# A change to a kernel

A Trainium2 kernel in Tile for eight cores. Each change is traced through the code before it is run; then its result is given, and at the end why.

## The inputs

From the reference program:

~~~python
kernel_name = 'mk_seq_preln_d1_jaxref_r8_647397'
~~~

The reference program's inputs, by name, type and shape, before any split over the cores:

~~~text
L0_attn_x: bfloat16 [1, 2048, 128]
L0_attn_W_in: bfloat16 [2564, 128]
L0_attn_dw_weight: bfloat16 [256, 4]
L0_attn_dw_bias: bfloat16 [256]
L0_attn_W_out: bfloat16 [128, 256]
L0_attn_skip: bfloat16 [256]
L0_attn_dt_bias: bfloat16 [4]
L0_attn_theta_raw: bfloat16 [4, 128]
L0_attn_k_raw: bfloat16 [4, 128]
L0_ffn_router_w: bfloat16 [128, 8]
L0_ffn_router_b: bfloat16 [8]
L0_ffn_sw1: bfloat16 [128, 256]
L0_ffn_sb1: bfloat16 [256]
L0_ffn_sw2: bfloat16 [256, 128]
L0_ffn_sb2: bfloat16 [128]
L0_ffn_rw1: bfloat16 [8, 128, 256]
L0_ffn_rb1: bfloat16 [8, 256]
L0_ffn_rw2: bfloat16 [8, 256, 128]
L0_ffn_rb2: bfloat16 [8, 128]
~~~

## The kernel

This version passes the check below. Parts that the changes do not touch are left out, as marked.

~~~python
import numpy as np
import ml_dtypes
import concourse.bass as bass
from concourse import mybir
BF = mybir.dt.bfloat16
H = mybir.dt.float16
F32 = mybir.dt.float32
AF = mybir.ActivationFunctionType
OP = mybir.AluOpType
HB = 0.2
DT_MIN, DT_MAX = 0.0001, 0.1
K_MAX = 0.5
LN_EPS = 1e-5
L2_EPS = 1e-8
NT = 16
NC = 32
NG = 4
# ... lines 18 to 29 left out
    c2, half, tau = t // 64, (t // 32) % 2, t % 32
    blk = (c2[:, None] == c2[None, :]) & (half[:, None] == half[None, :])
    tri = np.where(half[None, :] == 0, t[:, None] >= t[None, :], t[:, None] <= t[None, :]) & blk
    selr = np.zeros((128, 32))
    selr[t, np.where(half == 1, tau, 31 - tau)] = 1
    selm = np.zeros((128, 2, 2))
    selm[t, half, c2] = 1
# ... lines 37 to 39 left out
    mk16 = (t[:, None] % 16 == np.arange(16)[None, :])
    selc = np.zeros((128, 12))
    selc[32, [0, 2, 5, 6, 8]] = [1, -1, 1, 1, -1]
    selc[0, [1, 3, 4, 7, 9]] = [1, -1, -1, 1, -1]
# ... lines 44 to 47 left out
def kernel(tc, ins, outs):
    nc = tc.nc
    V, S, P, T = nc.vector, nc.scalar, nc.gpsimd, nc.tensor
# ... lines 51 to 57 left out
    with tc.sbuf_pool(name="sb", bufs=1) as sb, \
            tc.sbuf_pool(name="wk", bufs=2) as wk, \
            tc.tile_pool(name="pmm", bufs=3, space=bass.MemoryType.PSUM) as pmm, \
            tc.tile_pool(name="pe_", bufs=2, space=bass.MemoryType.PSUM) as pe_, \
            tc.tile_pool(name="pz", bufs=2, space=bass.MemoryType.PSUM) as pz, \
            tc.tile_pool(name="po", bufs=1, space=bass.MemoryType.PSUM) as po:
        def mm_tile(shape, dt=F32, nm="mm"):
            return pmm.tile(shape, dt, tag="mm", name=nm)
        def sc_tile(shape, dt=F32, nm="sc"):
            return pe_.tile(shape, dt, tag="e", name=nm)
        def z_tile(shape, dt=F32, nm="z"):
            return pz.tile(shape, dt, tag="z", name=nm)
        def o_tile(shape, dt=F32, nm="o"):
            return po.tile(shape, dt, tag="o", name=nm)
        def tsc(eng, o, a, s1, op0=OP.mult, s2=None, op1=None):
            if s2 is None:
                eng.tensor_scalar(out=o, in0=a, scalar1=s1, scalar2=None, op0=op0)
            else:
                eng.tensor_scalar(out=o, in0=a, scalar1=s1, scalar2=s2, op0=op0, op1=op1)
        def tt(eng, o, a, b, op=OP.mult):
            eng.tensor_tensor(out=o, in0=a, in1=b, op=op)
        def stt(eng, o, a, s, b, op0=OP.mult, op1=OP.add):
            eng.scalar_tensor_tensor(out=o, in0=a, scalar=s, in1=b, op0=op0, op1=op1)
# ... lines 81 to 85 left out
        wdt = sb.tile([128, 1], BF, name="wdt")
# ... lines 87 to 90 left out
        idb = cb[:, :]
# ... lines 92 to 96 left out
        P.dma_start(out=tk[:, 0, :], in_=g["theta_raw"][0].partition_broadcast(128))
        P.dma_start(out=tk[:, 1, :], in_=g["k_raw"][0].partition_broadcast(128))
# ... lines 99 to 104 left out
        selr = cf[:, 0:32]
        selm = cf[:, 32:36].rearrange("p (a b) -> p a b", a=2)
        ee = cf[:, 36:100]
        mk16 = cf[:, 100:116]
        idf = cf[:, 116:244]
        selc = cf[:, 244:256]
        idh = ch[:, 0:128]
        cmask = ch[:, 128:256]
        trih = ch[:, 256:384]
        eeh = ch[:, 384:448]
        id64 = ch[0:64, 0:64]
# ... lines 116 to 118 left out
        wxn = sb.tile([64, 128], BF, name="wxn")
        P.dma_start(out=wxn[:], in_=W[bass.ds(256 + head * 64, 64), :])
        wbc = sb.tile([128, 4, 128], BF, name="wbc")
        P.dma_start(out=wbc[:], in_=W[bass.ds(516 + head * 512, 512), :].rearrange("(g n) d -> n g d", n=128))
        dww = sb.tile([64, 4], BF, name="dww")
        nc.sync.dma_start(out=dww[:], in_=g["dw_weight"][:, :])
        spid = nc.sync.partition_id()
        shead = spid // 2
        snh = spid % 2
        wn = sb.tile([64, 4, 128], BF, name="wn")
        for gi in range(4):
            nc.sync.dma_start(out=wn[:, gi, :], in_=W[bass.ds(516 + shead * 512 + snh * 64 + gi * 128, 64), :])
        dwb = sb.tile([1, 64], BF, name="dwb")
        nc.sync.dma_start(out=dwb[:], in_=g["dw_bias"][:].unsqueeze(0))
        skb = sb.tile([128, 64], BF, name="skb")
        nc.sync.dma_start(out=skb[:], in_=g["skip"][:].partition_broadcast(128))
        wzn = sb.tile([128, 2, 128], BF, name="wzn")
        nc.sync.dma_start(out=wzn[:], in_=W[0:256, :].rearrange("(k p) d -> p k d", p=128))
        won = sb.tile([128, 256], BF, name="won")
        nc.sync.dma_start(out=won[:], in_=g["W_out"][:, :])
        ones = sb.tile([128, 128], BF, name="ones")
        V.memset(ones[:], 1.0)
        ebase = sb.tile([128, 8], F32, name="ebase")
        V.memset(ebase[:], float(np.e))
        nhalf = sb.tile([128, 2], F32, name="nhalf")
        V.memset(nhalf[:], -0.5)
        XT = sb.tile([128, 4 + 2048], H, name="XT")
        V.memset(XT[:, 0:4], 0.0)
        E = sb.tile([64, 33, 33], F32, name="E")
        V.memset(E[:], 0.0)
        V.memset(E[:, :, 0:1], 1.0)
        FSf = [sb.tile([128, 8, 68], H, name=f"FSf{i}") for i in range(NG)]
        FSg = [sb.tile([128, 8, 68], H, name=f"FSg{i}") for i in range(NG)]
        for i in range(NG):
# ... lines 153 to 160 stand in the diff
        V.memset(FG[:, 1, 1:2], -HB)
        cc = sb.tile([128, 7], F32, name="cc")
        dt2 = sb.tile([128, 2, 4, NT], H, name="dt2")
        dsq = sb.tile([128, NT], F32, name="dsq")
        ek = sb.tile([128, 2, 64], F32, name="ek")
        akr = sb.tile([128, 64], F32, name="akr")
        akh = sb.tile([128, 64], H, name="akh")
        RR = sb.tile([128, NT, 64], H, name="RR")
        cps = z_tile([128, 8], F32, "cps")
        dps = z_tile([128, 16], F32, "dps")
        xr = sb.tile([128, 2048], BF, name="xr")
        def raw(q):
            tp = mm_tile([128, 4, 128], BF, "tr")
            for j in range(4):
                T.transpose(tp[:, j, :], xin[:, 4 * q + j, :], idb)
            S.copy(xr[:, 512 * q:512 * q + 512], tp[:].rearrange("p a b -> p (a b)"))
        def dtmm(q):
            for j in range(4):
                k = 4 * q + j
                T.matmul(dps[:, k:k + 1], xr[:, 128 * k:128 * k + 128], wdt[:], start=True, stop=True)
        st = sb.tile([128, NT, 6], F32, name="st")
        mean = sb.tile([128, NT], F32, name="mean")
        rstd = sb.tile([128, NT], F32, name="rstd")
        nmr = sb.tile([128, NT], F32, name="nmr")
        xn = sb.tile([128, NT, 128], H, name="xn")
        nsw = sb.tile([128, 2], F32, name="nsw")
        lna = sb.tile([128, NT], F32, name="lna")
        lnb = sb.tile([128, NT], F32, name="lnb")
        def lnstat(lo, hi):
            sl = slice(lo, hi)
            me, mo = st[:, sl, 1], st[:, sl, 4]
            ve, vo = st[:, sl, 2], st[:, sl, 5]
            tt(V, lna[:, sl], me, mo, OP.subtract)
            tt(V, lnb[:, sl], ve, vo, OP.add)
            stt(V, lna[:, sl], lna[:, sl], 0.25, lna[:, sl], OP.mult, OP.mult)
            tsc(V, lnb[:, sl], lnb[:, sl], 1.0 / 128, OP.mult, LN_EPS, OP.add)
            tt(V, mean[:, sl], me, mo, OP.add)
            tt(V, lnb[:, sl], lnb[:, sl], lna[:, sl], OP.add)
            tsc(V, mean[:, sl], mean[:, sl], 0.5)
            S.activation(lnb[:, sl], lnb[:, sl], AF.Ln)
            S.activation(rstd[:, sl], lnb[:, sl], AF.Exp, scale=-0.5)
        def xn_act(k):
            S.activation(xn[:, k, :], xin[:, k, :], AF.Identity, scale=rstd[:, k:k + 1], bias=nmr[:, k:k + 1])
        def xn_dve(k):
            tsc(V, xn[:, k, :], xin[:, k, :], mean[:, k:k + 1], OP.subtract, rstd[:, k:k + 1], OP.mult)
        def xt_T(q):
            tp = sc_tile([128, 4, 128], H, "tp")
            for j in range(4):
                T.transpose(tp[:, j, :], xn[:, 4 * q + j, :], idh)
# ... lines 210 to 247 stand in the diff
            m = 1
            while m <= 16:
                eng.tensor_copy(out=tS[:, :, 0], in_=FG[:, :, m])
                tsc(eng, tS[:, 0, 1:2], FG[:, 1, m:m + 1], cnA)
                tsc(eng, tS[:, 1, 1:2], FG[:, 1, m:m + 1], cnk, OP.mult, FG[:, 0, m:m + 1], OP.add)
                tt(eng, tP[:, :, :, 0:m], FG[:, :, 1:m + 1].unsqueeze(1).to_broadcast([128, 2, 2, m]),
# ... lines 254 to 274 stand in the diff
            ([(By, dnk), (Bv, dn1)], [(By, dA)]),
# ... lines 276 to 288 stand in the diff
        scu = sb.tile([128, NT], F32, name="scu")
# ... lines 290 to 295 stand in the diff
        sz = sb.tile([128, 2, 256], H, name="sz")
        b1T = sb.tile([128, 2, 9], F32, name="b1T")
        b1n = sb.tile([9, 256], BF, name="b1n")
        PP = sb.tile([64, 33, 33], H, name="PP")
# ... lines 300 to 357 stand in the diff
            q, i = pairs[x]
            yp = mm_tile([128, 512], F32, "yp")
            T.matmul(yp[:], GR[:, i, :], XT[:, 4 + 512 * q:516 + 512 * q], start=True, stop=True)
            yps[x] = yp
            if x in POOL_EN:
                yc = wk.tile([128, 512], H, name="yc")
                S.copy(yc[:], yp[:])
                yps[x] = yc
        def en_mul(x):
            q, i = pairs[x]
            en = wk.tile([128, 512], H, name="en", bufs=4)
            tt(P if x in POOL_EN else V, en[:], yps[x][:], XT[:, 4 + 512 * q:516 + 512 * q])
            ens[x] = en
        def en_mm(x):
            q, i = pairs[x]
            for j in range(4):
                k = 4 * q + j
                T.matmul(nps[:, i, k:k + 1], ens[x][:, 128 * j:128 * j + 128], ones[:, 0:1], start=True, stop=True, skip_group_check=True)
        def ld(q):
# ... lines 377 to 382 stand in the diff
            for k in ks:
                for h2 in range(2):
# ... lines 385 to 404 stand in the diff
            for k in range(8):
                tk0 = 4 + 128 * (8 * q + k)
# ... lines 407 to 526 stand in the diff
        def emm(lo, hi):
            n = hi - lo
            ept = sc_tile([33, 8, 64], H, "ept")
            for i in range(lo, hi):
                T.transpose(ept[:, i - lo, :], PP[:, i, :], id64)
            S.copy(PTs[:, :, 1, lo - 1:hi - 1], ept[:, 0:n, 32:64].rearrange("p s c -> p c s"))
            S.copy(PTs[:, :, 0, 33 - hi:33 - lo].rearrange("p c s -> p s c")[:, ::-1, :], ept[:, 0:n, 0:32])
# ... lines 534 to 548 stand in the diff
        w2 = sb.tile([128, 9, 2, 128], BF, name="w2")
        nc.sync.dma_start(out=w1[:, 0:8, :], in_=g["f_rw1"].rearrange("e d h -> d e h"))
        nc.sync.dma_start(out=w1[:, 8, :], in_=g["f_sw1"][:, :])
        for hh in range(2):
            nc.sync.dma_start(out=w2[:, 0:8, hh, :], in_=g["f_rw2"][:, hh * 128:hh * 128 + 128, :].rearrange("e h d -> h e d"))
            nc.sync.dma_start(out=w2[:, 8, hh, :], in_=g["f_sw2"][hh * 128:hh * 128 + 128, :])
        nc.sync.dma_start(out=b1n[0:8, :], in_=g["f_rb1"][:, :])
        nc.sync.dma_start(out=b1n[8:9, :], in_=g["f_sb1"][:].unsqueeze(0))
        b2 = sb.tile([8, 128], BF, name="b2")
        nc.sync.dma_start(out=b2[:], in_=g["f_rb2"][:, :])
        b2s = sb.tile([1, 128], BF, name="b2s")
        nc.sync.dma_start(out=b2s[:], in_=g["f_sb2"][:].unsqueeze(0))
        rw = sb.tile([128, 8], BF, name="rw")
# ... lines 562 to 571 stand in the diff
        f2, g2 = ef[:, 0, 0, 1:32], ef[:, 1, 0, 1:32]
        t_ = sb.tile([128, 10, 31], F32, name="t_")
# ... lines 574 to 672 stand in the diff
                    c = 8 * gi + 2 * j + c2
                    if c < NC - 1:
                        T.matmul(kp[64 * c2:64 * c2 + 64, j, :], KTf[:, 128 * j + 64 * c2:128 * j + 64 * c2 + 64], psi(c), start=True, stop=True, skip_group_check=True)
            if gi < NG - 1:
                S.activation(KN[:], kp[:], AF.Copy, scale=1.0 / 16)
# ... lines 678 to 739 stand in the diff
            (recv,) = ccx.sems
            inc = ccx.remote_dma_broadcast_einops(
                REC[:].rearrange("p r k c -> p r (k c)"), O[:].rearrange("p k c -> p (k c)"), remote_sem=recv,
                rearrange="R p (S m) -> S p R m")
# ... lines 744 to 746 left out
        yp = sc_tile([128, 2, 2, 128], H, "ytp")
        yT = sb.tile([128, 2, 256], H, name="yT")
        for k in range(2):
            tt(V, yz[:, k], REC[:, 0:8:2, k, :], REC[:, 1:8:2, k, :], OP.add)
            tt(V, yzf[:, k], yzf[:, k], sz[:, k])
            for i in range(2):
                T.transpose(yp[:, i, k, :], yzf[:, k, 128 * i:128 * i + 128], idh)
        V.tensor_copy(out=yT[:], in_=yp[:].rearrange("p i k t -> p i (k t)"))
        x1 = sb.tile([128, 2, 128], F32, name="x1")
# ... lines 756 to 775 left out
        V.tensor_copy(out=x2T[:], in_=x2p[:].rearrange("p a b -> p (a b)"))
# ... lines 777 to 791 left out
        V.tensor_copy(out=lg[:], in_=rp[:])
        top = sb.tile([128, 2, 8], F32, name="top")
        ex = sb.tile([128, 2, 8], F32, name="ex")
# ... lines 795 to 803 left out
        V.reduce_sum(out=sm[:], in_=ex[:], axis=mybir.AxisListType.X)
        V.reciprocal(out=sm[:], in_=sm[:])
# ... lines 806 to 808 left out
        V.tensor_copy(out=wtb[:], in_=wt[:])
# ... lines 810 to 814 left out
        V.tensor_copy(out=wtT[:], in_=wtp[:])
# ... lines 816 to 844 left out
~~~

## The check

Each version is built for the chip and then run in the instruction-level simulator with its race detector on. The run must end, and the outputs must be finite and agree with the reference within bounds. A version can fail by a data race, a semaphore race, a deadlock, NaN or inf, wrong values, a read of memory that it has not written, or a refusal by the build. The simulator fills memory that was never written with NaN and refuses most reads of bytes that still belong to an earlier tile. Tile gives a tile its slot at its first write; tiles of one tag take their slots in the order in which the code first writes them, while other ready work may be reordered; a deadlock over slots is found when the kernel is built.

## Change 1, to the kernel above

~~~diff
--- before.py
+++ after.py
@@ -153,8 +153,6 @@
             V.memset(FSf[i][:, :, 32:34], 1.0)
             V.memset(FSg[i][:, :, 32:34], 0.0)
         WT = sb.tile([128, 9, 128], H, name="WT")
-        V.memset(WT[:, 6, 0:64], 0.0)
-        V.memset(WT[:, 8, 64:128], 0.0)
         FG = sb.tile([128, 2, 33], F32, name="FG")
         V.memset(FG[:, 0, 0:2], 1.0)
         V.memset(FG[:, 1, 0:1], 0.0)
@@ -210,38 +208,88 @@
             return tp
         def xt_copy(q, tp):
             S.copy(XT[:, 4 + 512 * q:516 + 512 * q], tp[:].rearrange("p a b -> p (a b)"))
+        wnh = sb.tile([64, 4, 128], H, name="wnh")
+        By, Bv, Cy, Cv = (wnh[:, i, :] for i in range(4))
+        wxh = sb.tile([64, 128], H, name="wxh")
+        dwf = sb.tile([64, 4], F32, name="dwf")
+        DG = sb.tile([64, 10, 64], H, name="DG")
+        dwbh = sb.tile([1, 64], BF, name="dwbh")
+        skh = sb.tile([128, 64], F32, name="skh")
+        P.memset(DG[:, 9, :], 0.0)
+        P.tensor_copy(out=wxh[:], in_=wxn[:])
+        P.tensor_copy(out=dwf[:], in_=dww[:])
+        tt(P, DG[:, 5:9, :], id64.unsqueeze(1).to_broadcast([64, 4, 64]), dwf[:].unsqueeze(2).to_broadcast([64, 4, 64]))
         raw(0)
+        T.matmul(cps[:, 6:7], ones[:], wdt[:], start=True, stop=True, skip_group_check=True)
         raw(1)
         S.activation(ek[:], tk[:], AF.Exp, scale=-1.0)
         S.activation(ek[:], ek[:], AF.Ln, bias=1.0)
         for k in range(8):
             V.bn_stats(out=st[:, k, :], in_=xin[:, k, :])
         raw(2)
-        S.activation(ek[:], ek[:], AF.Exp, scale=-1.0)
-        for o in (0, 64):
-            S.activation(akr[o:o + 32, :], ek[o:o + 32, 1, :], AF.Copy, scale=K_MAX)
-            S.activation(akr[o + 32:o + 64, :], ek[o + 32:o + 64, 0, :], AF.Square, scale=float(np.pi))
-        P.tensor_copy(out=akh[:], in_=akr[:])
-        tt(P, akh[64:128, :], akr[64:128, :], akh[64:128, :], OP.subtract)
         for k in range(8, 12):
             V.bn_stats(out=st[:, k, :], in_=xin[:, k, :])
         raw(3)
-        lnstat(0, 8)
-        for q in range(4):
-            dtmm(q)
-        for i in range(2):
-            T.matmul(cps[64 * i:64 * i + 64, 0:6], akr[0:64, :], selc[0:64, 6 * i:6 * i + 6], start=True, stop=True, skip_group_check=True)
-        T.matmul(cps[:, 6:7], ones[:], wdt[:], start=True, stop=True, skip_group_check=True)
         for k in range(12, 16):
             V.bn_stats(out=st[:, k, :], in_=xin[:, k, :])
         S.copy(nsw[:, 1:2], dtb[:])
         S.activation(nsw[:, 0:1], cps[:, 6:7], AF.Copy, scale=-1.0)
-        lnstat(8, 16)
+        lnstat(0, 16)
+        for q in range(4):
+            dtmm(q)
+        S.activation(ek[:], ek[:], AF.Exp, scale=-1.0)
+        dt = sb.tile([128, NT], F32, name="dt")
+        GR = sb.tile([128, 2, 128], H, name="GR")
+        stt(V, dt[:], mean[:], nsw[:, 0:1], dps[:])
+        xn_dve(0)
+        tt(V, dt[:], dt[:], rstd[:])
+        xn_dve(1)
+        tsc(V, dt[:], dt[:], nsw[:, 1:2], OP.add, 20.0, OP.min)
+        S.activation(dt[:], dt[:], AF.Exp)
+        S.activation(dt[:], dt[:], AF.Ln, bias=1.0)
+        stt(V, nmr[:], mean[:], -1.0, rstd[:], OP.mult, OP.mult)
+        xn_dve(2)
+        xn_dve(3)
+        gp = sc_tile([128, 2, 128], F32, "gp")
+        for i in range(2):
+            for j in range(2):
+                T.matmul(gp[:, i, :], wbc[:, 2 * i + j, :], wbc[:, 2 * i + j, :], start=(j == 0), stop=(j == 1))
+        tp0 = xt_T(0)
+        tsc(V, dt[:], dt[:], DT_MIN, OP.max, DT_MAX, OP.min)
+        for o in (0, 64):
+            S.activation(akr[o:o + 32, :], ek[o:o + 32, 1, :], AF.Copy, scale=K_MAX)
+            S.activation(akr[o + 32:o + 64, :], ek[o + 32:o + 64, 0, :], AF.Square, scale=float(np.pi))
+        S.copy(GR[:], gp[:])
+        P.tensor_copy(out=akh[:], in_=akr[:])
+        tt(P, akh[64:128, :], akr[64:128, :], akh[64:128, :], OP.subtract)
+        tt(P, RR[:], akh[:].unsqueeze(1).to_broadcast([128, NT, 64]), mk16.unsqueeze(2).to_broadcast([128, NT, 64]))
+        dl = sb.tile([128, 2, NT, 2], F32, name="dl")
+        xn_dve(4)
+        for hf in range(2):
+            tt(V, dl[:, hf, :, :], dt[:].unsqueeze(2).to_broadcast([128, NT, 2]),
+               selm[:, hf, :].unsqueeze(1).to_broadcast([128, NT, 2]))
+        dcp = z_tile([64, 32], F32, "dcp")
+        T.matmul(dcp[:], dl[:].rearrange("p a b c -> p (a b c)"), selr, start=True, stop=True)
+        for i in range(2):
+            T.matmul(cps[64 * i:64 * i + 64, 0:6], akr[0:64, :], selc[0:64, 6 * i:6 * i + 6], start=True, stop=True, skip_group_check=True)
+        xt_copy(0, tp0)
         S.copy(cc[:, 0:6], cps[:, 0:6])
-        tt(P, RR[:], akh[:].unsqueeze(1).to_broadcast([128, NT, 64]), mk16.unsqueeze(2).to_broadcast([128, NT, 64]))
+        cA, ck, cnA, cnk, ccd, cco = (cc[:, i:i + 1] for i in range(6))
         tsc(P, cc[64:128, 5:6], cc[64:128, 5:6], 0.0, OP.mult, -1.0, OP.add)
-        stt(V, nmr[:], mean[:], -1.0, rstd[:], OP.mult, OP.mult)
-        cA, ck, cnA, cnk, ccd, cco = (cc[:, i:i + 1] for i in range(6))
+        rho = sb.tile([64, 32], F32, name="rho")
+        pf = sb.tile([64, 32], F32, name="pf")
+        om = sb.tile([64, 32], F32, name="om")
+        dth = sb.tile([128, NT], H, name="dth")
+        V.tensor_copy(out=dth[:], in_=dt[:])
+        tt(V, dsq[:], dt[:], dt[:])
+        V.tensor_copy(out=dt2[:, 0, 0, :], in_=dt[:])
+        xn_dve(5)
+        V.tensor_copy(out=dt2[:, 0, 2, :], in_=dsq[:])
+        tsc(V, om[:], dcp[:], -1.0 / HB, OP.mult, 1.0, OP.add)
+        xn_dve(6)
+        V.reciprocal(out=rho[:], in_=om[:])
+        V.tensor_tensor_scan(out=pf[:], data0=om[:], data1=om[:], initial=1.0, op0=OP.mult, op1=OP.bypass)
+        tsc(V, rho[:], rho[:], -1.0, OP.add)
         tS = sb.tile([128, 2, 2], F32, name="tS")
         tP = sb.tile([128, 2, 2, 16], F32, name="tP")
         def tables(eng):
@@ -254,21 +302,8 @@
                    tS[:].unsqueeze(3).to_broadcast([128, 2, 2, m]))
                 tt(eng, FG[:, :, m + 1:2 * m + 1], tP[:, :, 0, 0:m], tP[:, :, 1, 0:m], OP.add)
                 m *= 2
-        wnh = sb.tile([64, 4, 128], H, name="wnh")
-        By, Bv, Cy, Cv = (wnh[:, i, :] for i in range(4))
-        wxh = sb.tile([64, 128], H, name="wxh")
-        dwf = sb.tile([64, 4], F32, name="dwf")
-        DG = sb.tile([64, 9, 64], H, name="DG")
-        dwbh = sb.tile([1, 64], BF, name="dwbh")
-        skh = sb.tile([128, 64], F32, name="skh")
-        A64, nA64, nk64 = cc[0:64, 0:1], cc[0:64, 2:3], cc[0:64, 3:4]
-        P.tensor_copy(out=dwf[:], in_=dww[:])
-        P.tensor_copy(out=wnh[:], in_=wn[:])
-        P.tensor_copy(out=wxh[:], in_=wxn[:])
-        P.tensor_copy(out=dwbh[:], in_=dwb[:])
-        tsc(P, skh[:], skb[:], 0.5)
-        tsc(P, cc[:, 6:7], cc[:, 0:1], cnk)
         dA, dnA, dnk, dnkA, dn1 = (DG[:, i, :] for i in range(5))
+        dz = DG[:, 9, :]
         terms = [
             ([(By, id64)], [(Bv, id64)]),
             ([(Bv, id64)], [(By, dnA), (Bv, dnk)]),
@@ -276,13 +311,11 @@
             ([(Cy, id64)], [(Cv, id64)]),
             ([(Cv, dnA)], [(Cy, id64), (Cv, dnk)]),
             ([(Cy, dnk), (Cv, dA)], [(Cy, dn1)]),
-            ([], [(By, dA)]),
+            ([(By, dz)], [(By, dA)]),
             ([(By, dA)], [(By, dnkA)]),
-            ([(By, dnA)], []),
+            ([(By, dnA)], [(By, dz)]),
         ]
         WXT = sb.tile([128, 4, 64], H, name="WXT")
-        GR = sb.tile([128, 2, 128], H, name="GR")
-        dth = sb.tile([128, NT], H, name="dth")
         XDT = sb.tile([128, 2048], H, name="XDT")
         u = sb.tile([128, NT, 64], H, name="u")
         nrm = sb.tile([128, 2, NT], F32, name="nrm")
@@ -290,6 +323,7 @@
         sku = sb.tile([128, NT, 64], F32, name="sku")
         U = sb.tile([128, NT, 64], H, name="U")
         LD2 = sb.tile([128, NT, 64], H, name="LD2")
+        IVs = [sb.tile([128, 8, 2, 32], H, name=f"IV{i}") for i in range(NG)]
         WZT = sb.tile([128, 256], BF, name="WZT")
         WOT = sb.tile([128, 2, 128], BF, name="WOT")
         XTo = sb.tile([128, 256], H, name="XTo")
@@ -300,58 +334,8 @@
         PTs = sb.tile([33, NC, 2, 32], H, name="PTs")
         TTT = sb.tile([33, 2, 128], H, name="TTT")
         dtT = sb.tile([128, 128], H, name="dtT")
-        def gram():
-            gp = sc_tile([128, 2, 128], F32, "gp")
-            for i in range(2):
-                for j in range(2):
-                    T.matmul(gp[:, i, :], wbc[:, 2 * i + j, :], wbc[:, 2 * i + j, :], start=(j == 0), stop=(j == 1))
-            S.copy(GR[:], gp[:])
-        dt = sb.tile([128, NT], F32, name="dt")
-        stt(V, dt[:], mean[:], nsw[:, 0:1], dps[:])
-        xn_dve(0)
-        xn_dve(1)
-        tt(V, dt[:], dt[:], rstd[:])
-        gram()
-        xn_dve(2)
-        tsc(V, dt[:], dt[:], nsw[:, 1:2], OP.add, 20.0, OP.min)
-        S.activation(dt[:], dt[:], AF.Exp)
-        S.activation(dt[:], dt[:], AF.Ln, bias=1.0)
-        xn_dve(3)
-        tp0 = xt_T(0)
-        for k in range(12, 14):
-            xn_act(k)
-        xt_copy(0, tp0)
-        xn_dve(4)
-        tsc(V, dt[:], dt[:], DT_MIN, OP.max, DT_MAX, OP.min)
-        dl = sb.tile([128, 2, NT, 2], F32, name="dl")
-        xn_dve(5)
-        for hf in range(2):
-            tt(V, dl[:, hf, :, :], dt[:].unsqueeze(2).to_broadcast([128, NT, 2]),
-               selm[:, hf, :].unsqueeze(1).to_broadcast([128, NT, 2]))
-        dcp = z_tile([64, 32], F32, "dcp")
-        T.matmul(dcp[:], dl[:].rearrange("p a b c -> p (a b c)"), selr, start=True, stop=True)
-        rho = sb.tile([64, 32], F32, name="rho")
-        pf = sb.tile([64, 32], F32, name="pf")
-        om = sb.tile([64, 32], F32, name="om")
-        for k in range(14, 16):
-            xn_act(k)
-        V.tensor_copy(out=dth[:], in_=dt[:])
-        tt(V, dsq[:], dt[:], dt[:])
-        V.tensor_copy(out=dt2[:, 0, 0, :], in_=dt[:])
-        V.tensor_copy(out=dt2[:, 0, 2, :], in_=dsq[:])
-        xn_dve(6)
-        tsc(V, om[:], dcp[:], -1.0 / HB, OP.mult, 1.0, OP.add)
-        xn_dve(7)
-        V.reciprocal(out=rho[:], in_=om[:])
-        tp1 = xt_T(1)
-        xt_copy(1, tp1)
-        V.tensor_tensor_scan(out=pf[:], data0=om[:], data1=om[:], initial=1.0, op0=OP.mult, op1=OP.bypass)
-        tsc(V, rho[:], rho[:], -1.0, OP.add)
-        tt(V, dt2[:, 0, 1, :], dt[:], dt2[:, 0, 0, :], OP.subtract)
-        tt(V, dt2[:, 0, 3, :], dsq[:], dt2[:, 0, 2, :], OP.subtract)
-        tables(P)
         nps = o_tile([128, 2, NT], F32, "nps")
-        POOL_EN = (5,)
+        POOL_EN = (1, 3)
         ens, yps = {}, {}
         pairs = [(q, i) for q in range(4) for i in range(2)]
         def yp_mm(x):
@@ -377,6 +361,13 @@
             ldp = mm_tile([128, 4, 64], F32, "ldp")
             T.matmul(ldp[:], dtT[:], RR[:, 4 * q:4 * q + 4, :], start=True, stop=True)
             S.activation(LD2[:, 4 * q:4 * q + 4, :], ldp[:], AF.Ln, bias=1.0)
+        def iv(gi):
+            lp = mm_tile([128, 4, 128], F32, "lp")
+            for j in range(4):
+                k = 4 * gi + j
+                for a in range(2):
+                    T.matmul(lp[64 * a:64 * a + 64, j, :], LD2[:, k, :], trih, start=True, stop=True, skip_group_check=True)
+            S.activation(IVs[gi][:].rearrange("p c a t -> p (c a t)"), lp[:].rearrange("p a b -> p (a b)"), AF.Exp, scale=-1.0)
         def weights(k0):
             ks = list(range(k0, min(k0 + 4, 9)))
             wp = sc_tile([128, 4, 128], F32, "wp")
@@ -385,20 +376,17 @@
                     ts_ = terms[k][h2]
                     for n, (src, dg) in enumerate(ts_):
                         T.matmul(wp[:, k - k0, 64 * h2:64 * h2 + 64], src, dg, start=(n == 0), stop=(n == len(ts_) - 1), skip_group_check=True)
-            if k0 == 0:
-                S.copy(WT[:, 0:4, :], wp[:])
-            elif k0 == 4:
-                S.copy(WT[:, 4:6, :], wp[:, 0:2, :])
-                S.copy(WT[:, 6, 64:128], wp[:, 2, 64:128])
-                S.copy(WT[:, 7, :], wp[:, 3, :])
-            else:
-                S.copy(WT[:, 8, 0:64], wp[:, 0, 0:64])
-        def xdt(q):
+            S.copy(WT[:, k0:k0 + len(ks), :], wp[:, 0:len(ks), :])
+        def xdt(q, eng):
             bc = mm_tile([128, 4, 128], F32, "bc")
             for j in range(4):
                 k = 4 * q + j
                 T.matmul(bc[:, j, :], dth[:, k:k + 1].to_broadcast([128, 128]), idh, start=True, stop=True)
-            return lambda: tt(V, XDT[:, 512 * q:512 * q + 512], bc[:].rearrange("p a b -> p (a b)"), XT[:, 4 + 512 * q:516 + 512 * q])
+            src = bc
+            if eng is P:
+                src = wk.tile([128, 4, 128], H, name="bcs")
+                S.copy(src[:], bc[:])
+            return lambda: tt(eng, XDT[:, 512 * q:512 * q + 512], src[:].rearrange("p a b -> p (a b)"), XT[:, 4 + 512 * q:516 + 512 * q])
         def conv(q):
             up = mm_tile([128, 8, 64], F32, "up")
             T.matmul(up[:], ones[0:1, 0:128], dwbh[:].unsqueeze(1).to_broadcast([1, 8, 64]), start=True, stop=False, skip_group_check=True)
@@ -407,120 +395,144 @@
                 for j in range(4):
                     T.matmul(up[:, k, :], XT[:, tk0 - 3 + j:tk0 - 3 + j + 128], WXT[:, j, :], start=False, stop=(j == 3), skip_group_check=True)
             S.activation(u[:, 8 * q:8 * q + 8, :], up[:], AF.Silu)
+        def umul(q):
+            tt(P, U[:, 8 * q:8 * q + 8], u[:, 8 * q:8 * q + 8], scu[:, 8 * q:8 * q + 8].unsqueeze(2).to_broadcast([128, 8, 64]))
+        def skmul(q):
+            tt(P, sku[:, 8 * q:8 * q + 8], u[:, 8 * q:8 * q + 8], skh[:].unsqueeze(1).to_broadcast([128, 8, 64]))
+        def k_mm(gi):
+            t0 = 512 * gi
+            xs = XT[:, 4 + t0:516 + t0]
+            xds = XDT[:, t0:t0 + 512]
+            xs4 = xs.rearrange("p (c a t) -> p c a t", c=8, a=2)
+            xds4 = xds.rearrange("p (c a t) -> p c a t", c=8, a=2)
+            pa = mm_tile([128, 8, 2, 32], F32, "pa")
+            paf = pa[:].rearrange("p c a t -> p (c a t)")
+            pb = mm_tile([128, 8, 2, 32], F32, "pb")
+            T.matmul(paf, WT[:, 6, :], xds, start=True, stop=False)
+            T.matmul(paf, WT[:, 0, :], xs, start=False, stop=True)
+            T.matmul(pb[:, :, 0, :], WT[:, 8, :], xds4[:, :, 0, :], start=True, stop=False, skip_group_check=True)
+            T.matmul(pb[:, :, 1, :], WT[:, 7, :], xds4[:, :, 1, :], start=False, stop=False, skip_group_check=True)
+            T.matmul(pb[:, :, 0, :], WT[:, 2, :], xs4[:, :, 0, :], start=False, stop=False, skip_group_check=True)
+            T.matmul(pb[:, :, 1, :], WT[:, 1, :], xs4[:, :, 1, :], start=False, stop=True, skip_group_check=True)
+            return pa, pb
+        def q_mm(gi):
+            t0 = 512 * gi
+            xs = XT[:, 4 + t0:516 + t0]
+            xs4 = xs.rearrange("p (c a t) -> p c a t", c=8, a=2)
+            pa = mm_tile([128, 8, 2, 32], F32, "pa")
+            pb = mm_tile([128, 8, 2, 32], F32, "pb")
+            T.matmul(pa[:].rearrange("p c a t -> p (c a t)"), WT[:, 3, :], xs, start=True, stop=True)
+            T.matmul(pb[:, :, 0, :], WT[:, 4, :], xs4[:, :, 0, :], start=True, stop=False, skip_group_check=True)
+            T.matmul(pb[:, :, 1, :], WT[:, 5, :], xs4[:, :, 1, :], start=False, stop=True, skip_group_check=True)
+            return pa, pb
+        k0ab = []
         def fill():
-            tp3 = xt_T(3)
-            xt_copy(3, tp3)
+            tp1 = xt_T(1)
+            xt_copy(1, tp1)
+            for k in range(12, 14):
+                xn_act(k)
             yp_mm(0)
+            xn_dve(8)
+            yield
             yp_mm(1)
-            xn_dve(8)
-            yield
+            en_mul(1)
+            tsc(P, cc[:, 6:7], cc[:, 0:1], cnk)
             xn_dve(9)
             yield
+            for k in range(14, 16):
+                xn_act(k)
             xn_dve(10)
-            dtp = None
             yield
             xn_dve(11)
             tp2 = xt_T(2)
             xt_copy(2, tp2)
-            nc.sync.dma_start(out=XTo[:], in_=XT[:, bass.ds(4 + spid * 256, 256)])
             yp_mm(2)
             yield
             en_mul(0)
+            tt(V, dt2[:, 0, 1, :], dt[:], dt2[:, 0, 0, :], OP.subtract)
+            tt(V, dt2[:, 0, 3, :], dsq[:], dt2[:, 0, 2, :], OP.subtract)
             V.tensor_copy(out=dt2[:, 1], in_=dt2[:, 0])
             dtp = z_tile([128, 128], H, "dtp")
             T.transpose(dtp[:], dt2[:].rearrange("p a b k -> p (a b k)"), idh)
             S.copy(dtT[:], dtp[:])
-            yield
-            en_mul(1)
+            tp3 = xt_T(3)
+            xt_copy(3, tp3)
+            nc.sync.dma_start(out=XTo[:], in_=XT[:, bass.ds(4 + spid * 256, 256)])
             yp_mm(3)
+            en_mul(3)
+            tables(P)
+            yield
+            en_mul(2)
+            yp_mm(4)
             en_mm(0)
-            for j in range(4):
-                S.activation(DG[:, 5 + j, :], id64, AF.Copy, scale=dwf[:, j:j + 1])
-            yield
-            en_mul(2)
+            en_mm(1)
+            yield
+            en_mul(4)
+            yp_mm(5)
+            ld(0)
+            en_mm(2)
+            yield
+            en_mul(5)
             yp_mm(6)
-            en_mm(1)
-            yield
-            en_mul(3)
+            ld(1)
+            en_mm(4)
+            yield
+            en_mul(6)
             yp_mm(7)
-            en_mm(2)
-            yield
-            en_mul(6)
-            yp_mm(4)
             en_mm(3)
+            ld(2)
+            en_mm(5)
+            yield
+            en_mul(7)
+            x0 = xdt(0, V)
+            ld(3)
+            iv(0)
+            en_mm(6)
+            yield
+            x0()
+            iv(1)
+            en_mm(7)
+            iv(2)
+            yield
+            tsc(V, nrm[:], nps[:], 0.0, OP.max, L2_EPS, OP.add)
+            S.activation(nrm[:], nrm[:], AF.Ln)
+            S.activation(nrm[:], nrm[:], AF.Exp, scale=-0.5)
+            iv(3)
+            S.preload_act_table_set("silu_and_others")
             xp = sc_tile([128, 4, 64], F32, "xp")
             for j in range(4):
                 T.matmul(xp[:, j, :], wxh[:], DG[:, 5 + j, :], start=True, stop=True)
             S.copy(WXT[:], xp[:])
             yield
-            en_mul(7)
-            yp_mm(5)
-            en_mm(6)
-            yield
-            en_mul(4)
-            x0 = xdt(0)
-            en_mm(7)
-            for i, sc_ in ((0, A64), (1, nA64), (2, nk64), (3, cc[0:64, 6:7])):
-                S.activation(DG[:, i, :], id64, AF.Copy, scale=sc_)
-            S.activation(DG[:, 4, :], id64, AF.Copy, scale=-1.0)
-            yield
-            en_mul(5)
-            x1 = xdt(1)
-            en_mm(4)
-            yield
-            x0()
-            ld(0)
-            en_mm(5)
-            yield
-            x1()
-            x2 = xdt(2)
-            ld(1)
-            yield
-            tsc(V, nrm[:], nps[:], 0.0, OP.max, L2_EPS, OP.add)
-            S.activation(nrm[:], nrm[:], AF.Ln)
-            S.activation(nrm[:], nrm[:], AF.Exp, scale=-0.5)
-            x2()
-            x3 = xdt(3)
-            ld(2)
-            yield
-            ld(3)
-            x3()
-            S.preload_act_table_set("silu_and_others")
+            yield
+            weights(0)
+            yield
             yield
             conv(0)
             yield
-            zt = sc_tile([128, 4, 128], BF, "zt")
-            for i in range(2):
-                T.transpose(zt[:, i, :], wzn[:, i, :], idb)
-                T.transpose(zt[:, 2 + i, :], won[:, 128 * i:128 * i + 128], idb)
-            S.copy(WZT[:], zt[:, 0:2, :].rearrange("p a b -> p (a b)"))
-            S.copy(WOT[:], zt[:, 2:4, :])
+            weights(4)
+            weights(8)
             yield
             tt(V, scu[:], dt[:], nrm[:, 0, :])
             tsc(V, nrm[:, 1, :], nrm[:, 1, :], 16.0)
-            tt(P, U[:, 0:8], u[:, 0:8], scu[:, 0:8].unsqueeze(2).to_broadcast([128, 8, 64]))
-            yield
-            zps = mm_tile([128, 2, 256], F32, "zgp")
-            for k in range(2):
-                T.matmul(zps[:, k, :], XTo[:, 128 * k:128 * k + 128], WZT[:], start=True, stop=True)
-            S.activation(sz[:], zps[:], AF.Silu)
-            yield
-            conv(1)
-            S.preload_act_table_set("natural_log_exp_and_others")
-            yield
-            weights(0)
-            yield
-            weights(4)
-            weights(8)
+            umul(0)
+            yield
+            k0ab.append(k_mm(0))
             yield
             ttp = sc_tile([33, 2, 128], F32, "ttp")
             for j in range(2):
                 T.transpose(ttp[:, j, :], FG[:, j, :], idf)
             S.copy(TTT[:], ttp[:])
-            tt(P, U[:, 8:16], u[:, 8:16], scu[:, 8:16].unsqueeze(2).to_broadcast([128, 8, 64]))
-            yield
+            yield
+            xdt(1, P)()
+            yield
+        P.tensor_copy(out=wnh[:], in_=wn[:])
+        P.tensor_copy(out=dwbh[:], in_=dwb[:])
+        tsc(P, skh[:], skb[:], 0.5)
+        tt(P, DG[:, 0:1, :], id64.unsqueeze(1), cc[0:64, 0:1].unsqueeze(2).to_broadcast([64, 1, 64]))
+        tt(P, DG[:, 1:3, :], id64.unsqueeze(1).to_broadcast([64, 2, 64]), cc[0:64, 2:4].unsqueeze(2).to_broadcast([64, 2, 64]))
         fl = fill()
-        batches = {8: (1, 9), 16: (9, 17), 24: (17, 25), 28: (25, 29), 32: (29, 33)}
+        batches = {8: (1, 9), 16: (9, 17), 24: (17, 25), 28: (25, 29)}
         def scale(lo, hi):
             n = hi - lo
             tt(V, PP[:, lo:hi, :], E[:, lo:hi, :], pf[:, lo - 1:hi - 1].unsqueeze(2).to_broadcast([64, n, 33]))
@@ -534,15 +546,25 @@
         for i in range(1, 33):
             stt(V, E[:, i, 1:i + 1], E[:, i - 1, 0:i], rho[:, i - 1:i], E[:, i - 1, 1:i + 1])
             next(fl, None)
-            if i in batches and i != 32:
+            if i == 1:
+                xn_dve(7)
+            if i in batches:
                 scale(*batches[i])
             if i in (10, 18, 26):
                 emm(i - 9, i - 1)
+            if i == 30:
+                emm(25, 29)
         for _ in fl:
             pass
         scale(29, 33)
-        emm(25, 33)
-        tt(P, sku[:], u[:], skh[:].unsqueeze(1).to_broadcast([128, NT, 64]))
+        EP = sb.tile([33, 64], H, name="EP")
+        epl = z_tile([33, 64], H, "epl")
+        T.transpose(epl[:], PP[:, 32, :], id64)
+        S.copy(EP[:], epl[:])
+        emm(29, 33)
+        ep = z_tile([128, 2, 2, 32], F32, "ep")
+        for fi in range(2):
+            T.matmul(ep[:, fi, :, :].rearrange("p a c -> p (a c)"), TTT[:, fi, :], EP[:], start=True, stop=True, skip_group_check=True)
         xown = sb.tile([128, 2, 128], BF, name="xown")
         nc.sync.dma_start(out=xown[:], in_=g["x"][0][bass.ds(spid * 256, 256), :].rearrange("(p two) d -> p two d", two=2))
         w1 = sb.tile([128, 9, 256], BF, name="w1")
@@ -562,10 +584,6 @@
         nc.sync.dma_start(out=rw[:], in_=g["f_router_w"][:, :])
         rb = sb.tile([1, 8], BF, name="rb")
         nc.sync.dma_start(out=rb[:], in_=g["f_router_b"][:].unsqueeze(0))
-        ep = sc_tile([128, 2, 2, 32], F32, "ep")
-        for fi in range(2):
-            T.matmul(ep[:, fi, 1, :], TTT[:, fi, :], PTs[:, :, 1, 31], start=True, stop=True)
-            T.matmul(ep[:, fi, 0, :], TTT[:, fi, :], PTs[:, :, 0, 0], start=True, stop=True)
         ef = sb.tile([128, 2, 2, 32], F32, name="ef")
         V.tensor_copy(out=ef[:], in_=ep[:])
         f1, g1 = ef[:, 0, 1, 0:31], ef[:, 1, 1, 0:31]
@@ -574,99 +592,64 @@
         Fp, Gp, m1, m2, m3, m4, de, rd, ro, rr = (t_[:, i, :] for i in range(10))
         SC = sb.tile([128, 31, 2], F32, name="SC")
         PSI = [sb.tile([128, 8, 2, 64], H, name=f"PSI{i}") for i in range(4)]
+        def mkpsi(i, a, eng):
+            n = 8 if i < 3 else 7
+            tt(eng, PSI[i][:, 0:n, a, :], eeh.unsqueeze(1).to_broadcast([128, n, 64]),
+               SC[:, 8 * i:8 * i + n, a].unsqueeze(2).to_broadcast([128, n, 64]))
         def trans():
             tt(V, m2, g1, g2)
             tt(V, m1, f1, f2)
             tt(V, m3, f1, g2)
             tt(V, m4, g1, f2)
-            yield
             stt(V, Fp, m2, cnA, m1)
             tt(V, m3, m3, m4, OP.add)
             stt(V, Gp, m2, cnk, m3)
-            yield
+            tt(V, m4, Fp, Fp)
             tsc(V, m1, Gp, cA)
-            tt(V, m2, Fp, Fp)
+            tsc(V, ro, Gp, cco)
             stt(V, m1, Fp, cnk, m1)
-            tsc(V, ro, Gp, cco)
-            yield
+            stt(V, rd, Gp, ccd, Fp)
             tt(V, m1, m1, Gp)
-            stt(V, rd, Gp, ccd, Fp)
-            tt(V, de, m1, m2, OP.add)
+            yield
+            tt(V, de, m1, m4, OP.add)
             V.reciprocal(out=rr, in_=de)
             yield
             for lo, a, b in ((0, rd, ro), (64, ro, rd)):
                 sl = slice(lo, lo + 64)
                 tt(V, SC[sl, :, 0], a[sl], rr[sl])
                 tt(V, SC[sl, :, 1], b[sl], rr[sl])
-            mkpsi(0, V)
-            yield
-        def mkpsi(i, eng):
-            n = 8 if i < 3 else 7
-            for a in range(2):
-                tt(eng, PSI[i][:, 0:n, a, :], eeh.unsqueeze(1).to_broadcast([128, n, 64]),
-                   SC[:, 8 * i:8 * i + n, a].unsqueeze(2).to_broadcast([128, n, 64]))
+            mkpsi(0, 1, P)
+            yield
+            mkpsi(0, 0, V)
+            yield
         O = sb.tile([128, NT, 64], H, name="O")
         KTs, QTs, KNs, STs = {}, {}, {}, {}
         def psi(c):
             return PSI[c // 8][:, c % 8, :, :].rearrange("p a b -> p (a b)")
-        def prod(gi):
-            t0 = 512 * gi
-            xs = XT[:, 4 + t0:516 + t0]
-            xds = XDT[:, t0:t0 + 512]
-            xs4 = xs.rearrange("p (c a t) -> p c a t", c=8, a=2)
-            xds4 = xds.rearrange("p (c a t) -> p c a t", c=8, a=2)
-            for fi, FS in ((0, FSf[gi]), (1, FSg[gi])):
-                fp = mm_tile([128, 8, 2, 32], F32, "fp")
-                T.matmul(fp[:].rearrange("p c a t -> p (c a t)"), TTT[:, fi, :],
-                         PTs[:, 8 * gi:8 * gi + 8, :, :].rearrange("p c a t -> p (c a t)"), start=True, stop=True)
-                S.copy(FS[:].rearrange("p c (a t) -> p c a t", a=2)[:, :, :, 0:32], fp[:])
-                yield
-            lp = mm_tile([128, 4, 128], F32, "lp")
-            for j in range(4):
-                k = 4 * gi + j
-                for a in range(2):
-                    T.matmul(lp[64 * a:64 * a + 64, j, :], LD2[:, k, :], trih, start=True, stop=True, skip_group_check=True)
-            IV = wk.tile([128, 8, 2, 32], H, name="IV")
-            S.activation(IV[:].rearrange("p c a t -> p (c a t)"), lp[:].rearrange("p a b -> p (a b)"), AF.Exp, scale=-1.0)
-            yield
-            def view(FS, off):
-                return FS[:, :, 0:66].rearrange("p c (a t) -> p c a t", a=2)[:, :, :, off:off + 32]
-            KT = wk.tile([128, 8, 2, 32], H, name="KT")
-            QT = wk.tile([128, 8, 2, 32], H, name="QT")
-            eng = V if gi == 0 else P
-            for which, dst, off in ((0, KT, 0), (1, QT, 1)):
-                pa = mm_tile([128, 8, 2, 32], F32, "pa")
-                paf = pa[:].rearrange("p c a t -> p (c a t)")
-                pb = mm_tile([128, 8, 2, 32], F32, "pb")
-                if which == 0:
-                    T.matmul(paf, WT[:, 6, :], xds, start=True, stop=False)
-                    T.matmul(paf, WT[:, 0, :], xs, start=False, stop=True)
-                    T.matmul(pb[:, :, 0, :], WT[:, 8, :], xds4[:, :, 0, :], start=True, stop=False, skip_group_check=True)
-                    T.matmul(pb[:, :, 1, :], WT[:, 7, :], xds4[:, :, 1, :], start=False, stop=False, skip_group_check=True)
-                    T.matmul(pb[:, :, 0, :], WT[:, 2, :], xs4[:, :, 0, :], start=False, stop=False, skip_group_check=True)
-                    T.matmul(pb[:, :, 1, :], WT[:, 1, :], xs4[:, :, 1, :], start=False, stop=True, skip_group_check=True)
-                else:
-                    T.matmul(paf, WT[:, 3, :], xs, start=True, stop=True)
-                    T.matmul(pb[:, :, 0, :], WT[:, 4, :], xs4[:, :, 0, :], start=True, stop=False, skip_group_check=True)
-                    T.matmul(pb[:, :, 1, :], WT[:, 5, :], xs4[:, :, 1, :], start=False, stop=True, skip_group_check=True)
-                p1 = wk.tile([128, 8, 2, 32], H, name="p1")
-                p2 = wk.tile([128, 8, 2, 32], H, name="p2")
-                tt(V, p1[:], pa[:], view(FSf[gi], off))
-                yield
-                tt(V, p2[:], pb[:], view(FSg[gi], off))
-                tt(eng, dst[:], p1[:], p2[:], OP.add)
-                if gi == 0:
-                    tt(V, dst[:, :, which, :], dst[:, :, which, :], IV[:, :, which, :])
-                yield
-            if gi > 0:
-                tt(V, KT[:, :, 0, :], KT[:, :, 0, :], IV[:, :, 0, :])
-                yield
-                tt(V, QT[:, :, 1, :], QT[:, :, 1, :], IV[:, :, 1, :])
-            if gi < NG - 1:
-                mkpsi(gi + 1, P)
-            KTf = KT[:].rearrange("p c a t -> p (c a t)")
-            QTf = QT[:].rearrange("p c a t -> p (c a t)")
-            kp = pe_.tile([128, 4, 128], F32, tag="e", name="kp")
+        def field(gi, fi, tile_fn):
+            fp = tile_fn([128, 8, 2, 32], F32, "fp")
+            T.matmul(fp[:].rearrange("p c a t -> p (c a t)"), TTT[:, fi, :],
+                     PTs[:, 8 * gi:8 * gi + 8, :, :].rearrange("p c a t -> p (c a t)"), start=True, stop=True)
+            S.copy((FSf, FSg)[fi][gi][:].rearrange("p c (a t) -> p c a t", a=2)[:, :, :, 0:32], fp[:])
+        def view(FS, off):
+            return FS[:, :, 0:66].rearrange("p c (a t) -> p c a t", a=2)[:, :, :, off:off + 32]
+        def prods(gi, which, pab, eng):
+            pa, pb = pab
+            dst = wk.tile([128, 8, 2, 32], H, name=("KT", "QT")[which], bufs=3)
+            p1 = wk.tile([128, 8, 2, 32], H, name="p1", bufs=3)
+            p2 = wk.tile([128, 8, 2, 32], H, name="p2", bufs=3)
+            tt(V, p1[:], pa[:], view(FSf[gi], which))
+            yield
+            tt(V, p2[:], pb[:], view(FSg[gi], which))
+            tt(eng, dst[:], p1[:], p2[:], OP.add)
+            (KTs, QTs)[which][gi] = dst
+            yield
+        def ivmul(gi, which):
+            dst = (KTs, QTs)[which][gi]
+            tt(V, dst[:, :, which, :], dst[:, :, which, :], IVs[gi][:, :, which, :])
+        def kn(gi):
+            KTf = KTs[gi][:].rearrange("p c a t -> p (c a t)")
+            kp = sc_tile([128, 4, 128], F32, "kp")
             KN = wk.tile([128, 4, 128], H, name="KN")
             for j in range(4):
                 for c2 in range(2):
@@ -678,62 +661,133 @@
             else:
                 S.activation(KN[:, 0:3], kp[:, 0:3], AF.Copy, scale=1.0 / 16)
                 S.activation(KN[0:64, 3], kp[0:64, 3], AF.Copy, scale=1.0 / 16)
-            yield
+            KNs[gi] = KN
+        def scores(gi):
+            KTf = KTs[gi][:].rearrange("p c a t -> p (c a t)")
+            QTf = QTs[gi][:].rearrange("p c a t -> p (c a t)")
             sp = sc_tile([128, 4, 128], F32, "sp")
             for j in range(4):
                 T.matmul(sp[:, j, :], KTf[:, 128 * j:128 * j + 128], QTf[:, 128 * j:128 * j + 128], start=True, stop=True)
             ST = wk.tile([128, 4, 128], H, name="ST")
             tt(V, ST[:], sp[:], cmask.unsqueeze(1).to_broadcast([128, 4, 128]))
-            QTs[gi], KNs[gi], STs[gi] = QTf, KN, ST
-            yield
+            STs[gi] = ST
         zb = {}
-        def chain(gi):
-            QTf, KN, ST = QTs[gi], KNs[gi], STs[gi]
-            for j in range(4):
-                k = 4 * gi + j
-                for c2 in range(2):
-                    c = 2 * k + c2
-                    if c == NC - 1:
-                        continue
-                    zp = z_tile([128, 64], F32, "zps")
-                    ps = slice(64 * c2, 64 * c2 + 64)
-                    T.matmul(zp[:], KN[ps, j, :], U[ps, k, :], start=True, stop=(c == 0))
-                    if c > 0:
-                        T.matmul(zp[:], psi(c), zb[c][:], start=False, stop=True)
-                    zn = wk.tile([128, 64], H, tag="zb", bufs=6, name="zb")
-                    if c2 == 0:
-                        V.tensor_copy(out=zn[:], in_=zp)
-                    else:
-                        S.copy(zn[:], zp[:])
-                    zb[c + 1] = zn
-                    yield
-                op_ = o_tile([128, 64], F32, "op_")
-                T.matmul(op_[:], ST[:, j, :], U[:, k, :], start=True, stop=False, skip_group_check=True)
-                for c2 in range(2):
-                    if 2 * k + c2 > 0:
-                        T.matmul(op_[64 * c2:64 * c2 + 64, :], QTf[:, 128 * j + 64 * c2:128 * j + 64 * c2 + 64], zb[2 * k + c2][:], start=False, stop=True, skip_group_check=True)
-                stt(V, O[:, k, :], op_[:], nrm[:, 1, k:k + 1], sku[:, k, :])
+        def zstep(c):
+            if c == NC - 1:
+                return
+            gi, k, c2 = c // 8, c // 2, c % 2
+            zp = z_tile([128, 64], F32, "zps")
+            ps = slice(64 * c2, 64 * c2 + 64)
+            T.matmul(zp[:], KNs[gi][ps, k % 4, :], U[ps, k, :], start=True, stop=(c == 0))
+            if c > 0:
+                T.matmul(zp[:], psi(c), zb[c][:], start=False, stop=True)
+            zn = wk.tile([128, 64], H, tag="zb", bufs=12, name="zb")
+            S.copy(zn[:], zp[:])
+            zb[c + 1] = zn
+        def ostep(k):
+            gi, j = k // 4, k % 4
+            QTf = QTs[gi][:].rearrange("p c a t -> p (c a t)")
+            op_ = o_tile([128, 64], F32, "op_")
+            T.matmul(op_[:], STs[gi][:, j, :], U[:, k, :], start=True, stop=False, skip_group_check=True)
+            for c2 in range(2):
+                if 2 * k + c2 > 0:
+                    T.matmul(op_[64 * c2:64 * c2 + 64, :], QTf[:, 128 * j + 64 * c2:128 * j + 64 * c2 + 64], zb[2 * k + c2][:], start=False, stop=True, skip_group_check=True)
+            stt(V, O[:, k, :], op_[:], nrm[:, 1, k:k + 1], sku[:, k, :])
+        field(0, 0, mm_tile)
+        field(0, 1, sc_tile)
+        tr = trans()
+        next(tr)
+        pk = prods(0, 0, k0ab[0], V)
+        next(pk)
+        next(tr)
+        next(pk)
+        next(tr)
+        ivmul(0, 0)
+        next(tr)
+        skmul(0)
+        kn(0)
+        q0 = q_mm(0)
+        pq = prods(0, 1, q0, V)
+        next(pq)
+        next(pq)
+        ivmul(0, 1)
+        def extras():
+            zt = mm_tile([128, 4, 128], BF, "zt")
+            for i in range(2):
+                T.transpose(zt[:, i, :], wzn[:, i, :], idb)
+                T.transpose(zt[:, 2 + i, :], won[:, 128 * i:128 * i + 128], idb)
+            S.copy(WZT[:], zt[:, 0:2, :].rearrange("p a b -> p (a b)"))
+            S.copy(WOT[:], zt[:, 2:4, :])
+            yield
+            conv(1)
+            umul(1)
+            yield
+            zps = mm_tile([128, 2, 256], F32, "zgp")
+            for k in range(2):
+                T.matmul(zps[:, k, :], XTo[:, 128 * k:128 * k + 128], WZT[:], start=True, stop=True)
+            S.activation(sz[:], zps[:], AF.Silu)
+            yield
+            bp = mm_tile([128, 2, 10], BF, "bp")
+            for i in range(2):
+                T.transpose(bp[:, i, 0:9], b1n[:, 128 * i:128 * i + 128], idb[0:9, 0:9])
+            S.copy(b1T[:], bp[:, :, 0:9])
+            S.preload_act_table_set("gelu_and_others")
+            yield
+        def groupA(gi):
+            field(gi, 0, mm_tile)
+            yield
+            field(gi, 1, mm_tile)
+            yield
+            pab = k_mm(gi)
+            pr = prods(gi, 0, pab, P)
+            next(pr)
+            yield
+            next(pr)
+            yield
+            pab = q_mm(gi)
+            pr = prods(gi, 1, pab, P)
+            next(pr)
+            yield
+            next(pr)
+            ivmul(gi, 0)
+            yield
+            mkpsi(gi, 0, P)
+            mkpsi(gi, 1, P)
+            ivmul(gi, 1)
+            yield
+        def groupB(gi):
+            kn(gi)
+            yield
+            scores(gi)
+            yield
+        def work():
+            scores(0)
+            yield
+            yield from groupA(1)
+            ex = extras()
+            yield from ex
+            x2 = xdt(2, P)
+            x2()
+            yield
+            yield from groupB(1)
+            x3 = xdt(3, P)
+            x3()
+            yield
+            skmul(1)
+            for gi in range(2, NG):
+                yield from groupA(gi)
                 yield
-        def weave(*gens):
-            gens = list(gens)
-            while gens:
-                for x in list(gens):
-                    try:
-                        next(x)
-                    except StopIteration:
-                        gens.remove(x)
-        p0 = prod(0)
-        next(p0)
-        tr = trans()
-        weave(tr, p0)
-        for gi in range(1, NG):
-            weave(chain(gi - 1), prod(gi))
-        weave(chain(NG - 1))
-        bp = sc_tile([128, 2, 10], BF, "bp")
-        for i in range(2):
-            T.transpose(bp[:, i, 0:9], b1n[:, 128 * i:128 * i + 128], idb[0:9, 0:9])
-        S.copy(b1T[:], bp[:, :, 0:9])
-        S.preload_act_table_set("gelu_and_others")
+                yield from groupB(gi)
+        wkr = work()
+        for k in range(NT):
+            zstep(2 * k)
+            next(wkr, None)
+            zstep(2 * k + 1)
+            next(wkr, None)
+            while (k + 1) % 4 == 0 and k + 1 < NT and (k + 1) // 4 not in STs:
+                next(wkr)
+            ostep(k)
+            next(wkr, None)
         ms.__exit__(None, None, None)
         REC = sb.tile([128, 8, 2, 64], H, name="REC")
         with tc.collective(replica_groups=groups, shared_outs=[REC[:]], sems=1) as ccx:
~~~

### Trace

1. Hunks in order, no judgement.
   - WT: two memsets are dropped.
   - Prologue: `wnh`, `wxh`, `dwf`, `DG` (now 10 rows), `dwbh` and `skh` are created earlier. Pool writes `DG[:, 9, :]` and `DG[:, 5:9, :]`. The dt chain, `gp`, `tp0`, `dcp` and `cc` are reordered. `xn_dve(0)` to `xn_dve(6)` stand here.
   - After `tables`: the old tile block is dropped and `dz = DG[:, 9, :]` is added. `terms` uses `dz` in place of empty lists.
   - `IVs` are four resident tiles. The old dt block, with `xn_dve(7)` and `xt_T(1)`, is dropped. `POOL_EN = (1, 3)`.
   - `iv` is added, `weights` makes one copy, and `xdt` takes an engine. `umul`, `skmul`, `k_mm` and `q_mm` are added.
   - `fill` is rewritten. Five lines before `fl = fill()` write `wnh`, `dwbh`, `skh` and DG rows 0, 1 and 2.
   - Scan loop: `xn_dve(7)` at `i == 1`, batch 32 dropped, `emm(25, 29)` at i = 30. `EP`, `epl` and `ep` move to tag z.
   - Tail: `prod`/`chain`/`weave` become `prods`, `kn`, `scores`, `zstep`, `ostep`, `work`. `KT`, `QT`, `p1` and `p2` have 3 slots, `zb` has 12.

2. WT without its memsets. `WT[:, 6, 0:64]` and `WT[:, 8, 64:128]` now come from `wp` through `([(By, dz)], ...)`. With k0 = 0, 4, 8 the copy takes 4, 4 and 1 rows, so rows 0..8 are all written. Row 6 is `wp` index 2 and both halves get a matmul. The first half multiplies By by row 9 of DG, zeroed by `P.memset(DG[:, 9, :], 0.0)`. This closes provided By is finite, and `P.tensor_copy(out=wnh[:], in_=wn[:])` stands before `fl = fill()`.

3. Tag z, two slots. `cps` and `dps` hold both when `dcp` is first written, and the last use of `cps` is now after `dcp`. Does that lock up? `dps` is last read by `stt(V, dt[:], mean[:], nsw[:, 0:1], dps[:])`, which does not depend on `dcp`. A slot from the free pool is therefore available. `dtp`, `epl` and `ep` follow after `om` has read `dcp` and `cc` has read `cps`. No cycle.

4. Second `start=True` into `cps`: columns 0:6 come after column 6 in the same bank. The Trainium skill's PSUM page says a first matmul clears bits over the bank, not data, and nothing accumulates here. Column 6 keeps its value. Harmless.

5. Which writer fills each of the 16 blocks of `xn`? Prologue: 0, 1, 2, 3, 4, 5, 6. In `fill`: `xn_dve(8)`, `xn_dve(9)`, `xn_dve(10)`, `xn_dve(11)`, `xn_act` for 12, 13, 14, 15. Block 7 has one writer only, in the scan loop: `if i == 1: xn_dve(7)`. The readers are `xt_T(q)`, through `xn[:, 4 * q + j, :]`, so q = 1 reads 4, 5, 6 and 7.

6. First trip of the loop by hand, i = 1. `stt(V, E[:, 1, 1:2], ...)` is issued, then `next(fl, None)`. The generator has not been advanced before, since `fl = fill()` only creates it. It therefore runs from its top: `tp1 = xt_T(1)` emits transposes of `xn[:, 4]` to `xn[:, 7]`, and `xt_copy(1, tp1)` copies to `XT[:, 516:1028]`. It continues to the first `yield`. Only then does the loop reach `xn_dve(7)`. In code order the read of block 7 precedes its only write.

7. Can scheduling rescue it? Dependencies are taken from the order in which accesses are traced, so `xn_dve(7)` is a write after a read and must wait for that transpose. The reordering of ready work cannot put it first. `xn` is one tile of `sb` with `bufs=1`, allocated once, so nothing printed wrote those 256 bytes per partition earlier. The transpose of `xn[:, 7, :]` reads never-written SBUF on every schedule. The removed block had `xn_dve(7)` ahead of `tp1 = xt_T(1)`, and the order has turned round.

8. DG rows against `dA, dnA, dnk, dnkA, dn1 = (DG[:, i, :] for i in range(5))`. The new writers are `DG[:, 0:1, :]`, `DG[:, 1:3, :]`, `DG[:, 5:9, :]` and row 9. Rows 3 and 4 had their writers in the removed fill lines, `for i, sc_ in ((0, A64), ... (3, cc[0:64, 6:7]))` and `S.activation(DG[:, 4, :], id64, AF.Copy, scale=-1.0)`. No added line writes either. `cc[:, 6:7]` is still computed in `fill`, but nothing printed consumes it. `weights(0)` uses `dn1` in term 2 or its neighbour, and `weights(4)` uses `dn1` in `([(Cy, dnk), (Cv, dA)], [(Cy, dn1)])` and `dnkA` in `([(By, dA)], [(By, dnkA)])`. These are reads of unwritten SBUF by TensorE, later than step 6.

9. Tag mm, three slots. In `fill`, `yp` 1, 3 are copied to `yc` at once; `yp` 0, 2, 4, 5, 6, 7 are each read by an `en_mul` about one trip later, so at most two are held beside an `ldp` or `lp`. `k_mm(0)` holds two until `prods(0, 0, ...)`. Meanwhile `xdt(1, P)` uses the third and frees it with `S.copy(src[:], bc[:])`, and `field(0, 0, mm_tile)` then takes it. In `groupA`, both tiles of `k_mm` are read before `q_mm` allocates. No cycle found.

10. `en`, four slots: the write order is 1, 0, 3, 2, 4, 5, 6, 7. `en_mm(0)` and `en_mm(1)` stand before `en_mul(4)`, `en_mm(2)` before `en_mul(5)`, `en_mm(4)` before `en_mul(6)`, `en_mm(3)` and `en_mm(5)` before `en_mul(7)`. This is sufficient. Tag o: `nps` is read into `nrm` before the first `op_`.

11. The tail: `kn(0)` and `scores(0)` precede `zstep(0)` and `ostep(0)`, `scores(0)` being the first part of `work` run by `next` after `zstep(0)`. Before `ostep(3)` the `while` advances `work` until `STs[1]` exists, which is call 15. `KN(2)` comes at call 25, by which time every `zstep` up to 13 is emitted, so the slot of `KN(0)` is free. `U[:, 8:16]` is written in `extras`, before `zstep(16)`. This part holds.

12. Pool operands: `en_mul` for 1 and 3 reads `yc`, and `xdt(.., P)` reads `bcs`, both SBUF, so the rule that GpSimd cannot touch PSUM is kept. `mkpsi` and `umul` read SBUF tiles only.

13. Weighing. The fault met first is step 6: the transposes of the first `fill` trip read `xn[:, 7, :]` before its only writer, certain on every schedule. Step 8 adds a second certain unwritten read. The simulator's fill there is NaN, so the same fault could also show as NaN in `XT`, but its nature is an uninitialised read. The slot traces gave no build deadlock ahead of it. Forecast: a read of never-written memory.

Verdict before the run: it reads memory that it has not written, or goes out of bounds (chance of passing: 3 in 100).

### Result

The version produced NaN or inf.

~~~text
concourse.bass_interp.WorkerFailure: Worker process crashed during simulation: 1 (exit code 1), 2 (exit code 1), 3 (exit code 1), 4 (exit code 1), 5 (exit code 1), 6 (exit code 1), 7 (exit code 1), 8 (exit code 1)
Worker 1 raised bass_rust.NonfiniteError: tp_376 has 16384 nan elements, 25%
(The other workers' errors are in this exception's `raised`, and on stderr.)
~~~

## Trying a fix

Steps 5 to 7 hold: `tp_376`, [128, 4, 128], has 65536 elements, and its 16384 NaN (25%) are the block transposed from `xn[:, 7, :]`. Step 8 holds too: DG rows 3 and 4 need writers. `xn_dve(7)` must precede `xt_T(1)`; the top of `fill` keeps it in trip one.

~~~diff
--- before.py
+++ after.py
@@ -428,4 +428,5 @@
         k0ab = []
         def fill():
+            xn_dve(7)
             tp1 = xt_T(1)
             xt_copy(1, tp1)
@@ -438,4 +439,5 @@
             en_mul(1)
             tsc(P, cc[:, 6:7], cc[:, 0:1], cnk)
+            tt(P, DG[:, 3:4, :], id64.unsqueeze(1), cc[0:64, 6:7].unsqueeze(2).to_broadcast([64, 1, 64]))
             xn_dve(9)
             yield
@@ -530,4 +532,5 @@
         P.tensor_copy(out=dwbh[:], in_=dwb[:])
         tsc(P, skh[:], skb[:], 0.5)
+        tsc(P, DG[:, 4, :], id64, -1.0)
         tt(P, DG[:, 0:1, :], id64.unsqueeze(1), cc[0:64, 0:1].unsqueeze(2).to_broadcast([64, 1, 64]))
         tt(P, DG[:, 1:3, :], id64.unsqueeze(1).to_broadcast([64, 2, 64]), cc[0:64, 2:4].unsqueeze(2).to_broadcast([64, 2, 64]))
@@ -547,6 +550,4 @@
             stt(V, E[:, i, 1:i + 1], E[:, i - 1, 0:i], rho[:, i - 1:i], E[:, i - 1, 1:i + 1])
             next(fl, None)
-            if i == 1:
-                xn_dve(7)
             if i in batches:
                 scale(*batches[i])
~~~

All four blocks are written before `xt_T(1)`. Row 3 follows `cc[:, 6:7]`, row 4 precedes `fill`, and both precede `weights(0)`, so rows 0 to 9 of DG all have writers. No tile or slot is added. The remaining risk is a fault hidden behind the early NaN, in the rewritten tail or in the numerical bounds; the recounted calls of `work` and the written ranges show none, so a pass is likely. Chance of passing: 86 in 100.

The patched version passed the check.

The pass confirms the read order as the cure: block 7 is now written before `xt_T(1)` reads it. It does not prove the DG hunks, which no run tested alone; the printed readers of rows 3 and 4 make them needed. The patch gives up only the place of `xn_dve(7)` in the loop body and keeps it in trip one. No further place shows the slip. The patched version was not run on a chip.

## Why change 1 failed

Tile takes dependencies in traced order, and a generator's body is traced where `next` runs it. The check fills unwritten memory with NaN. Before the change, straight-line code placed block 7's write ahead of its reader, and lines in `fill` wrote DG rows 3 and 4. A row that loses its writer needs another one before `weights` reads it.

On a chip (not run) the harm is real too: the transpose would take whatever bytes the SBUF held as block 7, and `xt_copy(1, tp1)` would put them in `XT`, which feeds `yp_mm`, `conv` and the weight products.

The trace in hindsight. The forecast was right about the faulty read but not about how it shows: it expected an unwritten-read failure, while the run reported NaN, which step 13 only allowed as an alternative. Step 6 decided it.

Step 1 is false: "`EP`, `epl` and `ep` move to tag z"; `EP` is an `sb` tile. Step 9 is false: "about one trip later"; `yp` 0 is made in trip 1 and read in trip 5, `yp` 2 in trip 4 and read in trip 6. At most two are still held. Step 8 guesses "term 2 or its neighbour"; it is index 2.

Step 8's second fault is real in the code, but the failing run stopped before reporting it. The patched version writes DG row 4 before `fl = fill()` and row 3 in the second trip of `fill`, both ahead of `weights(0)`.

To carry over. When a tile's writes are spread between a loop body and a generator that the loop advances, list the writer of each block and trace each `next`, from the first, to see that every block is written before its reader is emitted.
